# A change to a kernel

A Trainium2 kernel in Tile for eight cores. Each change is traced through the code before it is run; then its result is given, and at the end why.

## The reference

~~~python
import numpy as np
import jax
import jax.numpy as jnp
def _softmax(x, axis=-1):
    return jax.nn.softmax(x, axis=axis)
def _gelu(x):
    return jax.nn.gelu(x, approximate=True)
def _silu(x):
    return jax.nn.silu(x)
def _sigmoid(x):
    return jax.nn.sigmoid(x)
def _layernorm(x, axis=-1, eps=1e-05):
    m = jnp.mean(x, axis=axis, keepdims=True)
    v = jnp.var(x, axis=axis, keepdims=True)
    return (x - m) / jnp.sqrt(v + eps)
def _scatter_add(tgt, idx, src, axis=0):
    return tgt.at[idx].add(src)
def _segment_sum(src, seg, n):
    return jax.ops.segment_sum(src, seg, n)
kernel_name = 'mk_sandwich_d1_jaxref_r8_deb0f5'
def setup_float32(seed: int=0):
    np.random.seed(seed)
    _w = jnp.asarray
    def _L0_attn_setup():
        import jax, jax.numpy as jnp
        import numpy as np
        B, S, H = (4, 512, 128)
        GAMMA = 0.96875
        def decay_mask(seq_len, gamma, dtype=jnp.float32):
            i = jnp.arange(seq_len)[:, None]
            j = jnp.arange(seq_len)[None, :]
            exp = (i - j).astype(dtype)
            return jnp.where(i >= j, jnp.power(jnp.asarray(gamma, dtype), exp), jnp.zeros((), dtype))
        key = jax.random.key(0)
        ks = jax.random.split(key, 6)
        sc = 1.0 / np.sqrt(H)
        return {'x': jax.random.normal(ks[0], (B, S, H), dtype=jnp.float32), 'Wq': jax.random.normal(ks[1], (H, H), dtype=jnp.float32) * sc, 'bq': jax.random.normal(ks[2], (H,), dtype=jnp.float32) * 0.01, 'Wk': jax.random.normal(ks[3], (H, H), dtype=jnp.float32) * sc, 'bk': jax.random.normal(ks[4], (H,), dtype=jnp.float32) * 0.01, 'Wv': jax.random.normal(ks[5], (H, H), dtype=jnp.float32) * sc}
    _L0_attn_in = _L0_attn_setup()
    def _L0_ffn_setup():
        import jax, jax.numpy as jnp
        import numpy as np
        D_IN, D_HID = (128, 512)
        def _ternary(key, shape):
            return jax.random.randint(key, shape, -1, 2).astype(jnp.float32)
        def _tlin(x, w, s):
            return jnp.einsum('bsi,oi->bso', x, w) * s
        key = jax.random.key(0)
        ks = jax.random.split(key, 12)
        inv = lambda fan: 1.0 / np.sqrt(fan).astype(np.float32)
        return {'x': jax.random.normal(ks[0], (4, 256, D_IN), dtype=jnp.float32), 'w1_w': _ternary(ks[1], (D_HID, D_IN)), 'w1_s': jax.random.uniform(ks[2], (D_HID,), dtype=jnp.float32) * inv(D_IN), 'w2_w': _ternary(ks[3], (D_HID, D_IN)), 'w2_s': jax.random.uniform(ks[4], (D_HID,), dtype=jnp.float32) * inv(D_IN), 'h1_w': _ternary(ks[5], (D_HID, D_HID)), 'h1_s': jax.random.uniform(ks[6], (D_HID,), dtype=jnp.float32) * inv(D_HID), 'h2_w': _ternary(ks[7], (D_HID, D_HID)), 'h2_s': jax.random.uniform(ks[8], (D_HID,), dtype=jnp.float32) * inv(D_HID), 'w3_w': _ternary(ks[9], (D_IN, D_HID)), 'w3_s': jax.random.uniform(ks[10], (D_IN,), dtype=jnp.float32) * inv(D_HID)}
    _L0_ffn_in = _L0_ffn_setup()
    _d = {'L0_attn_x': _L0_attn_in['x'], 'L0_attn_Wq': _L0_attn_in['Wq'], 'L0_attn_bq': _L0_attn_in['bq'], 'L0_attn_Wk': _L0_attn_in['Wk'], 'L0_attn_bk': _L0_attn_in['bk'], 'L0_attn_Wv': _L0_attn_in['Wv'], 'L0_ffn_w1_w': _L0_ffn_in['w1_w'], 'L0_ffn_w1_s': _L0_ffn_in['w1_s'], 'L0_ffn_w2_w': _L0_ffn_in['w2_w'], 'L0_ffn_w2_s': _L0_ffn_in['w2_s'], 'L0_ffn_h1_w': _L0_ffn_in['h1_w'], 'L0_ffn_h1_s': _L0_ffn_in['h1_s'], 'L0_ffn_h2_w': _L0_ffn_in['h2_w'], 'L0_ffn_h2_s': _L0_ffn_in['h2_s'], 'L0_ffn_w3_w': _L0_ffn_in['w3_w'], 'L0_ffn_w3_s': _L0_ffn_in['w3_s']}
    _x0 = _d['L0_attn_x']
    _d['L0_attn_x'] = jax.random.normal(jax.random.fold_in(jax.random.key(0), 1), (8, 1024, 128), dtype=_x0.dtype)
    del _x0
    return _d
def reference_float32(L0_attn_x, L0_attn_Wq, L0_attn_bq, L0_attn_Wk, L0_attn_bk, L0_attn_Wv, L0_ffn_w1_w, L0_ffn_w1_s, L0_ffn_w2_w, L0_ffn_w2_s, L0_ffn_h1_w, L0_ffn_h1_s, L0_ffn_h2_w, L0_ffn_h2_s, L0_ffn_w3_w, L0_ffn_w3_s):
    def _L0_attn_ref(x, Wq, bq, Wk, bk, Wv):
        import jax, jax.numpy as jnp
        import numpy as np
        B, S, H = (4, 512, 128)
        GAMMA = 0.96875
        def decay_mask(seq_len, gamma, dtype=jnp.float32):
            i = jnp.arange(seq_len)[:, None]
            j = jnp.arange(seq_len)[None, :]
            exp = (i - j).astype(dtype)
            return jnp.where(i >= j, jnp.power(jnp.asarray(gamma, dtype), exp), jnp.zeros((), dtype))
        seq_len = x.shape[1]
        q = jnp.einsum('bsh,oh->bso', x, Wq) + bq
        k = jnp.einsum('bsh,oh->bso', x, Wk) + bk
        v = jnp.einsum('bsh,oh->bso', x, Wv)
        D = decay_mask(seq_len, GAMMA, x.dtype)
        scores = jnp.einsum('bqh,bkh->bqk', q, k) * D[None]
        return jnp.einsum('bqk,bkh->bqh', scores, v)
    def _L0_ffn_ref(x, w1_w, w1_s, w2_w, w2_s, h1_w, h1_s, h2_w, h2_s, w3_w, w3_s):
        import jax, jax.numpy as jnp
        import numpy as np
        D_IN, D_HID = (128, 512)
        def _ternary(key, shape):
            return jax.random.randint(key, shape, -1, 2).astype(jnp.float32)
        def _tlin(x, w, s):
            return jnp.einsum('bsi,oi->bso', x, w) * s
        h = jax.nn.silu(_tlin(x, w1_w, w1_s)) * _tlin(x, w2_w, w2_s)
        h = jax.nn.gelu(_tlin(h, h1_w, h1_s), approximate=False)
        h = jax.nn.gelu(_tlin(h, h2_w, h2_s), approximate=False)
        return _tlin(h, w3_w, w3_s)
    x = L0_attn_x
    x = x + _layernorm(_L0_attn_ref(_layernorm(x, axis=-1), L0_attn_Wq, L0_attn_bq, L0_attn_Wk, L0_attn_bk, L0_attn_Wv), axis=-1)
    x = x + _layernorm(_L0_ffn_ref(_layernorm(x, axis=-1), L0_ffn_w1_w, L0_ffn_w1_s, L0_ffn_w2_w, L0_ffn_w2_s, L0_ffn_h1_w, L0_ffn_h1_s, L0_ffn_h2_w, L0_ffn_h2_s, L0_ffn_w3_w, L0_ffn_w3_s), axis=-1)
    return x
_drawn_inputs = setup_float32
def setup_float32(seed=0):
    import zlib
    import numpy as np
    out = dict(_drawn_inputs(seed))
    spreads = {}
    factors = {'L0_attn_bq': 6.818, 'L0_attn_bk': 8.0}
    for name, (base, spread) in spreads.items():
        noise = np.random.default_rng([zlib.crc32(name.encode()), seed]).standard_normal(out[name].shape)
        drawn = base * np.exp(spread * noise) if base else spread * noise
        out[name] = jnp.asarray(drawn.astype(out[name].dtype))
    for name, factor in factors.items():
        out[name] = (out[name] * factor).astype(out[name].dtype)
    return out
def setup_inputs():
    return {k: jnp.asarray(v).astype(jnp.bfloat16) for k, v in setup_float32(0).items()}
def reference(**inputs):
    out = reference_float32(**{k: v.astype(jnp.float32) for k, v in inputs.items()})
    return jax.tree.map(lambda v: v.astype(jnp.bfloat16), out)
~~~

## The kernel

This version passes the check below. Lines that stand in the diff are not repeated here, as marked.

~~~python
# ... lines 1 to 224 stand in the diff
~~~

## The check

Each version is built for the chip and then run in the instruction-level simulator with its race detector on. The run must end, and the outputs must be finite and agree with the reference within bounds. A version can fail by a data race, a semaphore race, a deadlock, NaN or inf, wrong values, a read of memory that it has not written, or a refusal by the build. The simulator fills memory that was never written with NaN and refuses most reads of bytes that still belong to an earlier tile. Tile gives a tile its slot at its first write; tiles of one tag take their slots in the order in which the code first writes them, while other ready work may be reordered; a deadlock over slots is found when the kernel is built.

## Change 1, to the kernel above

~~~diff
--- before.py
+++ after.py
@@ -1,224 +1,428 @@
 import numpy as np
+import ml_dtypes
 from concourse import mybir
 BF = mybir.dt.bfloat16
 F32 = mybir.dt.float32
 AF = mybir.ActivationFunctionType
 OP = mybir.AluOpType
+ET = mybir.EngineType
 GAMMA = 0.96875
 EPS = 1e-5
 def input_shard_spec():
     return {"L0_attn_x": (("core_a", "core_b", "hbm"), None, None)}
 def kernel(tc, ins, outs):
     nc = tc.nc
+    PE, ACT, DVE, POOL = nc.tensor, nc.scalar, nc.vector, nc.gpsimd
     out = outs[0]
     x_d = ins["L0_attn_x"][0]
     p = np.arange(128)
-    t = np.arange(2)
-    pos = 2 * p[:, None] + t[None, :]
+    pos = 2 * p[:, None] + np.arange(2)[None, :]
     colpos = pos.T.reshape(256)
     g = np.float64(GAMMA)
-    qdec = np.broadcast_to(g ** colpos, (128, 256))
-    mask = (g ** (-pos))[:, :, None] * (colpos[None, None, :] >= pos[:, :, None])
-    kdec = np.stack([g ** (-(256.0 * q + pos)) for q in range(4)], axis=1).reshape(128, 8)
-    ident = np.eye(128)
-    cent = np.eye(128) - 1.0 / 128.0
-    cst_np = np.concatenate([qdec, mask.reshape(128, 512), kdec], axis=1).astype(np.float32)
-    cst_d = nc.inline_tensor(cst_np, name="cst")
-    import ml_dtypes
-    idc_d = nc.inline_tensor(np.concatenate([ident, cent], axis=1).astype(ml_dtypes.bfloat16), name="idc")
+    causal = (colpos[None, None, :] >= pos[:, :, None]).reshape(128, 512)
+    idc_np = np.concatenate([np.eye(128), np.eye(128) - 1.0 / 128.0], axis=1)
+    idc_d = nc.inline_tensor(idc_np.astype(ml_dtypes.bfloat16), name="idc")
+    msk_d = nc.inline_tensor(causal.astype(ml_dtypes.bfloat16), name="msk")
+    cst_d = nc.inline_tensor(np.concatenate([g ** pos, EPS * g ** (-2.0 * pos)], axis=1).astype(np.float32), name="cst")
     with (
         tc.sbuf_pool(name="const", bufs=1) as cp,
-        tc.sbuf_pool(name="work", bufs=2) as wp,
-        tc.psum_pool(name="pmm", bufs=4) as pmm,
-        tc.psum_pool(name="ptp", bufs=2) as ptp,
+        tc.sbuf_pool(name="work", bufs=4) as wp,
+        tc.psum_pool(name="pmm", bufs=5) as pmm,
         tc.psum_pool(name="pac", bufs=1) as pac,
+        tc.manual_schedule(engines={ET.PE, ET.Activation, ET.DVE, ET.Pool}),
     ):
+        def mm():
+            return pmm.tile([128, 512], F32, name="mm")
         every = [cp.tile([128, 8, 2, 128], BF, name=f"every{q}") for q in range(4)]
+        x_sb = cp.tile([128, 8, 128], BF, name="x_sb")
+        xv = x_d.rearrange("(q p t) h -> p q t h", q=4, p=128)
+        xs = x_sb[:].rearrange("p (q t) h -> p q t h", t=2)
+        wn = cp.tile([128, 3, 128], BF, name="wn")
+        xT = [cp.tile([128, 1, 512], BF, name=f"xT{h}") for h in range(2)]
+        idc = cp.tile([128, 2, 128], BF, name="idc")
+        msk = cp.tile([128, 512], BF, name="msk")
+        cst = cp.tile([128, 4], F32, name="cst")
+        brep = cp.tile([128, 2, 128], BF, name="brep")
+        srow = cp.tile([17, 128], BF, name="srow")
+        w12T = cp.tile([128, 2, 512], BF, name="w12T")
+        hT = [cp.tile([128, 4, 512], BF, name=f"hT{i}") for i in range(2)]
+        w3n = cp.tile([128, 512], BF, name="w3n")
+        sy = nc.sync
+        sy.dma_start(out=wn[:, 0, :], in_=ins["L0_attn_Wq"][:, :])
+        POOL.dma_start(out=idc[:], in_=idc_d[:, :].rearrange("p (a b) -> p a b", a=2))
+        sy.dma_start(out=xs[:, 0:2], in_=xv[:, 0:2])
+        sy.dma_start(out=wn[:, 1, :], in_=ins["L0_attn_Wk"][:, :])
+        sy.dma_start_transpose(out=xT[0][:], in_=x_d[0:512, :])
+        POOL.dma_start(out=wn[:, 2, :], in_=ins["L0_attn_Wv"][:, :])
+        POOL.dma_start(out=brep[:, 1, :], in_=ins["L0_attn_bk"].rearrange("(o h) -> o h", o=1).broadcast_to([128, 128]))
+        POOL.dma_start(out=brep[:, 0, :], in_=ins["L0_attn_bq"].rearrange("(o h) -> o h", o=1).broadcast_to([128, 128]))
+        sy.dma_start(out=msk[:], in_=msk_d[:, :])
+        POOL.dma_start(out=cst[:], in_=cst_d[:, :])
+        sy.dma_start(out=xs[:, 2:4], in_=xv[:, 2:4])
+        sy.dma_start_transpose(out=xT[1][:], in_=x_d[512:1024, :])
+        sy.dma_start_transpose(out=w12T[:, 0:1, :], in_=ins["L0_ffn_w1_w"][:, :])
+        sy.dma_start_transpose(out=w12T[:, 1:2, :], in_=ins["L0_ffn_w2_w"][:, :])
+        for i, n in enumerate(("w1_s", "w2_s", "h1_s", "h2_s")):
+            POOL.dma_start(out=srow[4 * i:4 * i + 4, :], in_=ins["L0_ffn_" + n].rearrange("(m p) -> m p", m=4))
+        POOL.dma_start(out=srow[16:17, :], in_=ins["L0_ffn_w3_s"].rearrange("(m p) -> m p", m=1))
+        sy.dma_start_transpose(out=hT[0][:], in_=ins["L0_ffn_h1_w"][:, :])
+        sy.dma_start(out=w3n[:], in_=ins["L0_ffn_w3_w"][:, :])
+        sy.dma_start_transpose(out=hT[1][:], in_=ins["L0_ffn_h2_w"][:, :])
+        ID, CE = idc[:, 0, :], idc[:, 1, :]
+        GPOS, EPSG = cst[:, 0:2], cst[:, 2:4]
+        mh = cp.tile([128, 4], F32, name="mh")
+        epst = cp.tile([128, 1], F32, name="epst")
+        jk = cp.tile([128, 4], F32, name="jk")
+        DVE.memset(epst[:], EPS)
+        DVE.memset(mh[:], -0.5)
+        ACT.activation(jk[:, 0:1], epst[:], AF.Sqrt)
+        def rstd_act(dst, var, bias):
+            sd = wp.tile([128, 2], F32, name="rs_sd")
+            ACT.activation(sd[:], var, AF.Sqrt, bias=bias)
+            DVE.reciprocal(dst, sd[:])
+            return sd
+        def rstd_pool(dst, var, eps_add=None):
+            n = var.shape[1]
+            if eps_add is not None:
+                tmp = wp.tile([128, 2], F32, name="rs_tmp")
+                POOL.tensor_scalar(tmp[:, :n], var, eps_add[0], eps_add[1], OP.mult, OP.add)
+                var = tmp[:, :n]
+            POOL.tensor_tensor(dst, var, mh[:, :n], OP.pow)
+        wT = cp.tile([128, 3, 128], BF, name="wT")
+        w1 = cp.tile([128, 3, 128], BF, name="w1")
+        ps_w = [None, None]
+        def prep_stage1():
+            ps_w[0] = mm()
+            for i in range(2):
+                PE.matmul(ps_w[0][:, 128 * i:128 * i + 128], lhsT=wn[:, i, :], rhs=ID, start=True, stop=True)
+            ACT.activation(w1[:, 0:2].rearrange("p a b -> p (a b)"), ps_w[0][:, :256], AF.Copy)
+        def prep_stage2():
+            ps_w[1] = mm()
+            PE.matmul(ps_w[1][:, 0:256], lhsT=CE, rhs=w1[:, 0:2].rearrange("p a b -> p (a b)"), start=True, stop=True)
+            ACT.activation(wT[:, 0:2].rearrange("p a b -> p (a b)"), ps_w[1][:, :256], AF.Copy)
+        def prep_v1():
+            PE.matmul(ps_w[0][:, 256:384], lhsT=wn[:, 2, :], rhs=CE, start=True, stop=True)
+            ACT.activation(w1[:, 2, :], ps_w[0][:, 256:384], AF.Copy)
+        def prep_v2():
+            PE.matmul(ps_w[1][:, 256:384], lhsT=CE, rhs=w1[:, 2, :], start=True, stop=True)
+            ACT.activation(wT[:, 2, :], ps_w[1][:, 256:384], AF.Copy)
+        x1 = cp.tile([128, 8, 128], F32, name="x1")
+        x1nT = [cp.tile([128, 512], BF, name=f"x1nT{h}") for h in range(2)]
+        Sps = pac.tile([128, 128], F32, name="Sps")
+        pa = pac.tile([128, 4, 128], F32, name="pa")
+        tps = pac.tile([128, 4, 256], BF, name="tps")
+        Q = [dict() for _ in range(4)]
+        def T(q, key, shape, dt=F32):
+            Q[q][key] = t = cp.tile(shape, dt, name=f"{key}_{q}")
+            return t
+        def stats(q, key, src):
+            st = wp.tile([128, 2, 6], F32, name=key + "_st")
+            ag = T(q, key, [128, 2, 2])
+            for t in range(2):
+                DVE.bn_stats(st[:, t, :], src[:, 2 * q + t, :])
+            for t in range(2):
+                DVE.bn_aggr(ag[:, t, :], st[:, t, :])
+        def ln1_sd(q):
+            sd = T(q, "sd", [128, 2])
+            ACT.activation(sd[:], Q[q]["l1"][:, :, 1], AF.Sqrt, bias=epst[:])
+        def ln1_diag(q, split):
+            dg = T(q, "dg", [128, 2, 128], BF)
+            sd = Q[q]["sd"]
+            DVE.tensor_scalar(dg[:, 0, :], ID, sd[:, 0:1], None, OP.mult)
+            if split:
+                ACT.activation(dg[:, 1, :], ID, AF.Copy, scale=sd[:, 1:2])
+            else:
+                DVE.tensor_scalar(dg[:, 1, :], ID, sd[:, 1:2], None, OP.mult)
+        def ln1_small(q):
+            var = Q[q]["l1"][:, :, 1]
+            vs = T(q, "vs", [128, 2])
+            ep = T(q, "ep", [128, 2])
+            DVE.scalar_tensor_tensor(vs[:], var, EPS, GPOS, OP.add, OP.mult)
+            DVE.reciprocal(vs[:], vs[:])
+            DVE.scalar_tensor_tensor(ep[:], var, EPS, EPSG, OP.add, OP.mult)
+        def xcols(q, t=None):
+            v = xT[q // 2][:, 0, 256 * (q % 2):256 * (q % 2) + 256].rearrange("h (p t) -> h t p", t=2)
+            return v if t is None else v[:, t, :]
+        def qk_mm(q):
+            ps = Q[q]["pqk"] = mm()
+            for i, w in enumerate((1, 0)):
+                PE.matmul(ps[:, 256 * i:256 * i + 256].rearrange("h (t p) -> h t p", t=2), lhsT=wT[:, w, :], rhs=xcols(q), start=True, stop=False, skip_group_check=True)
+        def qk_bias(q):
+            ps, dg = Q[q]["pqk"], Q[q]["dg"]
+            for i, w in enumerate((1, 0)):
+                PE.matmul(ps[:, 256 * i:256 * i + 256], lhsT=brep[:, w, :], rhs=dg[:].rearrange("p a b -> p (a b)"), start=False, stop=True, skip_group_check=True)
+        def qk_evac(q, eng=(0, 1)):
+            kT, qT = T(q, "kT", [128, 256], BF), T(q, "qT", [128, 256], BF)
+            for i, d in enumerate((kT, qT)):
+                src = Q[q]["pqk"][:, 256 * i:256 * i + 256]
+                if eng[i] == 0:
+                    ACT.activation(d[:], src, AF.Copy)
+                else:
+                    DVE.tensor_copy(d[:], src)
+        def kv_mm(q):
+            ps = Q[q]["pkv"] = mm()
+            for t in range(2):
+                o = 256 * t
+                if q < 3:
+                    PE.matmul(ps[:, o:o + 256], lhsT=xcols(q, t), rhs=wT[:, 1:3, :].rearrange("p a b -> p (a b)"), start=True, stop=False, skip_group_check=True)
+                    PE.matmul(ps[:, o:o + 128], lhsT=Q[q]["dg"][:, t, :], rhs=brep[:, 1, :], start=False, stop=True, skip_group_check=True)
+                else:
+                    PE.matmul(ps[:, o + 128:o + 256], lhsT=xcols(q, t), rhs=wT[:, 2, :], start=True, stop=True)
+        def v_evac(q, dve=False):
+            v = T(q, "v", [128, 2, 128], BF)
+            for t in range(2):
+                src, vs = Q[q]["pkv"][:, 256 * t + 128:256 * t + 256], Q[q]["vs"][:, t:t + 1]
+                if dve:
+                    DVE.tensor_scalar(v[:, t, :], src, vs, None, OP.mult)
+                else:
+                    ACT.activation(v[:, t, :], src, AF.Copy, scale=vs)
+        def kn_evac(q, dve=False):
+            kn = T(q, "kn", [128, 2, 128], BF)
+            src = Q[q]["pkv"][:].rearrange("p (t a) -> p t a", t=2)[:, :, 0:128]
+            sc = float(GAMMA ** (-256 * q))
+            if dve:
+                DVE.tensor_scalar(kn[:], src, sc, None, OP.mult)
+            else:
+                ACT.activation(kn[:], src, AF.Copy, scale=sc)
+        def scores(q):
+            ps = Q[q]["psc"] = mm()
+            for t in range(2):
+                PE.matmul(ps[:, 256 * t:256 * t + 256], lhsT=Q[q]["kT"][:, 128 * t:128 * t + 128], rhs=Q[q]["qT"][:], start=True, stop=True)
+        def mask(q):
+            s = T(q, "sc", [128, 2, 256], BF)
+            DVE.tensor_tensor(s[:].rearrange("p a b -> p (a b)"), Q[q]["psc"][:], msk[:], OP.mult)
+        def state(q):
+            for t in range(2):
+                PE.matmul(Sps[:], lhsT=Q[q]["kn"][:, t, :], rhs=Q[q]["v"][:, t, :], start=(q == 0 and t == 0), stop=(t == 1), skip_group_check=True)
+        def snap(q, dve=False):
+            S = T(q, "S", [128, 128], BF)
+            sc = float(GAMMA ** (256 * (q + 1)))
+            if dve:
+                DVE.tensor_scalar(S[:], Sps[:], sc, None, OP.mult)
+            else:
+                ACT.activation(S[:], Sps[:], AF.Copy, scale=sc)
+        def pv(q):
+            s, v = Q[q]["sc"], Q[q]["v"]
+            for t in range(2):
+                cs = slice(128 * t, 128 * t + 128)
+                o = pa[:, 2 * (q % 2) + t, :]
+                PE.matmul(o, lhsT=s[:, 0, cs], rhs=v[:, 0, :], start=True, stop=False)
+                PE.matmul(o, lhsT=s[:, 1, cs], rhs=v[:, 1, :], start=False, stop=(q == 0))
+                if q > 0:
+                    PE.matmul(o, lhsT=Q[q]["qT"][:, cs], rhs=Q[q - 1]["S"][:], start=False, stop=True)
+        def squares(q):
+            ss = T(q, "ss", [128, 2])
+            junk = wp.tile([128, 128], BF, name="junk")
+            for t in range(2):
+                ACT.activation(junk[:], pa[:, 2 * (q % 2) + t, :], AF.Square, accum_out=ss[:, t:t + 1])
+        def ra(q, pool):
+            va, r = T(q, "va", [128, 2]), T(q, "ra", [128, 2])
+            DVE.scalar_tensor_tensor(va[:], Q[q]["ss"][:], 1.0 / 128.0, Q[q]["ep"][:], OP.mult, OP.add)
+            if pool:
+                rstd_pool(r[:], va[:])
+            else:
+                rstd_act(r[:], va[:], 0.0)
+        def resid1(q):
+            for t in range(2):
+                c = 2 * q + t
+                DVE.scalar_tensor_tensor(x1[:, c, :], pa[:, c % 4, :], Q[q]["ra"][:, t:t + 1], x_sb[:, c, :], OP.mult, OP.add)
+        def r2(q, pool):
+            r = T(q, "r2", [128, 2])
+            if pool:
+                rstd_pool(r[:], Q[q]["l2"][:, :, 1], (1.0, EPS))
+            else:
+                return rstd_act(r[:], Q[q]["l2"][:, :, 1], epst[:])
+        def xn2(q):
+            xn = T(q, "xn", [128, 2, 128], BF)
+            for t in range(2):
+                DVE.tensor_scalar(xn[:, t, :], x1[:, 2 * q + t, :], Q[q]["l2"][:, t, 0:1], Q[q]["r2"][:, t:t + 1], OP.subtract, OP.mult)
+        def xn2_T(q):
+            for t in range(2):
+                PE.transpose(tps[:, q, 128 * t:128 * t + 128], Q[q]["xn"][:, t, :], ID)
+        def xn2_evac(q):
+            DVE.tensor_copy(x1nT[q // 2][:, 256 * (q % 2):256 * (q % 2) + 256], tps[:, q, :])
+        scol = cp.tile([128, 17], F32, name="scol")
+        w3s = cp.tile([128, 512], BF, name="w3s")
+        w3T = cp.tile([128, 4, 128], BF, name="w3T")
+        def scales():
+            ps = mm()
+            PE.matmul(ps[:, 0:17], lhsT=srow[:], rhs=idc[0:17, 0, 0:17], start=True, stop=True)
+            DVE.tensor_copy(scol[:], ps[:, 0:17])
+        def w3_scale():
+            DVE.tensor_scalar(w3s[:], w3n[:], scol[:, 16:17], None, OP.mult)
+        def w3_T():
+            ps = mm()
+            for kt in range(4):
+                PE.matmul(ps[:, 128 * kt:128 * kt + 128], lhsT=w3s[:, 128 * kt:128 * kt + 128], rhs=CE, start=True, stop=True)
+            ACT.activation(w3T[:].rearrange("p a b -> p (a b)"), ps[:], AF.Copy)
+        prep_stage1()
+        stats(0, "l1", x_sb)
+        prep_stage2()
+        ln1_sd(0)
+        ln1_diag(0, True)
+        stats(1, "l1", x_sb)
+        qk_mm(0)
+        qk_bias(0)
+        ln1_sd(1)
+        qk_evac(0)
+        prep_v1()
+        prep_v2()
+        ln1_diag(1, False)
+        ln1_small(0)
+        scores(0)
+        mask(0)
+        kv_mm(0)
+        qk_mm(1)
+        qk_bias(1)
+        v_evac(0)
+        qk_evac(1)
+        kn_evac(0)
+        pv(0)
+        scores(1)
+        ln1_small(1)
+        mask(1)
+        squares(0)
+        kv_mm(1)
+        v_evac(1)
+        state(0)
+        snap(0)
+        ra(0, False)
+        pv(1)
+        resid1(0)
+        squares(1)
+        stats(0, "l2", x1)
+        ra(1, False)
+        r2(0, False)
+        resid1(1)
+        xn2(0)
+        xn2_T(0)
+        stats(1, "l2", x1)
+        kn_evac(1)
+        state(1)
+        snap(1)
+        sd = r2(1, False)
+        xn2_evac(0)
+        stats(2, "l1", x_sb)
+        ln1_sd(2)
+        stats(3, "l1", x_sb)
+        ln1_sd(3)
+        xn2(1)
+        xn2_T(1)
+        xn2_evac(1)
+        ACT.activation(jk[:, 1:2], Q[3]["sd"][:, 0:1], AF.Silu)
+        scales()
         with tc.collective(
             replica_groups=[list(range(8))], shared_outs=[e[:] for e in every], sems=4
         ) as cc:
-            x_sb = cp.tile([128, 8, 128], BF, name="x_sb")
-            xv = x_d.rearrange("(q p t) h -> p q t h", q=4, p=128)
-            for q in range(4):
-                nc.sync.dma_start(out=x_sb[:, 2 * q:2 * q + 2, :], in_=xv[:, q])
-            idc = cp.tile([128, 2, 128], BF, name="idc")
-            nc.scalar.dma_start(out=idc[:], in_=idc_d[:, :].rearrange("p (a b) -> p a b", a=2))
-            ID, CE = idc[:, 0, :], idc[:, 1, :]
-            wqkv = cp.tile([128, 3, 128], BF, name="wqkv")
-            for i, n in enumerate(("Wq", "Wk", "Wv")):
-                nc.scalar.dma_start(out=wqkv[:, i, :], in_=ins["L0_attn_" + n][:, :])
-            cst = cp.tile([128, 776], F32, name="cst")
-            nc.scalar.dma_start(out=cst[:], in_=cst_d[:, :])
-            vecb = cp.tile([128, 19], BF, name="vecb")
-            nc.gpsimd.dma_start(out=vecb[:, 0:1], in_=ins["L0_attn_bq"][:].rearrange("(p o) -> p o", o=1))
-            nc.gpsimd.dma_start(out=vecb[:, 1:2], in_=ins["L0_attn_bk"][:].rearrange("(p o) -> p o", o=1))
-            nc.gpsimd.dma_start(out=vecb[:, 2:3], in_=ins["L0_ffn_w3_s"][:].rearrange("(p o) -> p o", o=1))
-            for i, n in enumerate(("w1_s", "w2_s", "h1_s", "h2_s")):
-                nc.gpsimd.dma_start(out=vecb[:, 3 + 4 * i:7 + 4 * i], in_=ins["L0_ffn_" + n][:].rearrange("(p m) -> p m", m=4))
-            w12n = cp.tile([128, 2, 4, 128], BF, name="w12n")
-            nc.sync.dma_start(out=w12n[:, 0], in_=ins["L0_ffn_w1_w"].rearrange("(p m) i -> p m i", m=4))
-            nc.sync.dma_start(out=w12n[:, 1], in_=ins["L0_ffn_w2_w"].rearrange("(p m) i -> p m i", m=4))
-            h1n = cp.tile([128, 4, 512], BF, name="h1n")
-            nc.sync.dma_start(out=h1n[:], in_=ins["L0_ffn_h1_w"].rearrange("(p m) i -> p m i", m=4))
-            h2n = cp.tile([128, 4, 512], BF, name="h2n")
-            nc.sync.dma_start(out=h2n[:], in_=ins["L0_ffn_h2_w"].rearrange("(p m) i -> p m i", m=4))
-            w3n = cp.tile([128, 512], BF, name="w3n")
-            nc.sync.dma_start(out=w3n[:], in_=ins["L0_ffn_w3_w"][:, :])
-            vec = cp.tile([128, 19], F32, name="vec")
-            nc.gpsimd.tensor_copy(vec[:], vecb[:])
-            bq, bk, s3 = vec[:, 0:1], vec[:, 1:2], vec[:, 2:3]
+            G = [cp.tile([128, 4, 512], BF, name=f"g{h}") for h in range(2)]
+            U1 = [cp.tile([128, 4, 512], BF, name=f"u1{h}") for h in range(2)]
+            U2 = [cp.tile([128, 4, 512], BF, name=f"u2{h}") for h in range(2)]
             def scl(i, m):
-                return vec[:, 3 + 4 * i + m:4 + 4 * i + m]
-            QDEC = cst[:, 0:256]
-            MASK = cst[:, 256:768]
-            KDEC = cst[:, 768:776]
-            mh = cp.tile([128, 8], F32, name="mh")
-            nc.gpsimd.memset(mh[:], -0.5)
-            def rstd(dst, var, n, scale=None):
-                tmp = wp.tile([128, 8], F32, name="rs_tmp", bufs=4)
-                if scale is None:
-                    nc.gpsimd.tensor_scalar(tmp[:, :n], var, EPS, None, OP.add)
-                else:
-                    nc.gpsimd.tensor_scalar(tmp[:, :n], var, scale, EPS, OP.mult, OP.add)
-                nc.gpsimd.tensor_tensor(dst, tmp[:, :n], mh[:, :n], OP.pow)
-            wT = cp.tile([128, 3, 128], BF, name="wT")
-            ps = pmm.tile([128, 512], F32, name="mm")
-            for i in range(3):
-                nc.tensor.matmul(ps[:, 128 * i:128 * i + 128], lhsT=wqkv[:, i, :], rhs=(CE if i == 2 else ID), start=True, stop=True)
-            nc.scalar.activation(wT[:].rearrange("p a b -> p (a b)"), ps[:, :384], AF.Copy)
-            xn = cp.tile([128, 8, 128], BF, name="xn")
-            xnT = cp.tile([128, 4, 256], BF, name="xnT")
-            def layernorm_T(src, dst, dstT, q):
-                st = wp.tile([128, 2, 6], F32, name="ln_st", bufs=3)
-                ag = wp.tile([128, 2, 2], F32, name="ln_ag", bufs=3)
-                rs = wp.tile([128, 2], F32, name="ln_rs", bufs=3)
-                for tt in range(2):
-                    nc.vector.bn_stats(st[:, tt, :], src[:, 2 * q + tt, :])
-                    nc.vector.bn_aggr(ag[:, tt, :], st[:, tt, :])
-                rstd(rs[:], ag[:, :, 1], 2)
-                for tt in range(2):
-                    nc.vector.tensor_scalar(dst[:, 2 * q + tt, :], src[:, 2 * q + tt, :], ag[:, tt, 0:1], rs[:, tt:tt + 1], OP.subtract, OP.mult)
-                pt = ptp.tile([128, 1024], BF, name="tp")
-                for tt in range(2):
-                    nc.tensor.transpose(pt[:, 128 * tt:128 * tt + 128], dst[:, 2 * q + tt, :], ID)
-                nc.vector.tensor_copy(dstT, pt[:, :256])
-            x1 = cp.tile([128, 8, 128], F32, name="x1")
-            x1n = cp.tile([128, 8, 128], BF, name="x1n")
-            x1nT = [cp.tile([128, 512], BF, name=f"x1nT{h}") for h in range(2)]
-            Sps = pac.tile([128, 128], F32, name="Sps")
-            S_sb = None
-            for q in range(4):
-                layernorm_T(x_sb, xn, xnT[:, q, :], q)
-                pq = pmm.tile([128, 512], F32, name="mm")
-                nc.tensor.matmul(pq[:, 0:256], lhsT=wT[:, 0, :], rhs=xnT[:, q, :], start=True, stop=True)
-                nc.tensor.matmul(pq[:, 256:512], lhsT=wT[:, 1, :], rhs=xnT[:, q, :], start=True, stop=True)
-                qT = wp.tile([128, 256], BF, name="qT")
-                kT = wp.tile([128, 256], BF, name="kT")
-                nc.vector.scalar_tensor_tensor(qT[:], pq[:, 0:256], bq, QDEC, OP.add, OP.mult)
-                nc.scalar.activation(kT[:], pq[:, 256:512], AF.Identity, bias=bk)
-                pv = pmm.tile([128, 512], F32, name="mm")
-                for tt in range(2):
-                    nc.tensor.matmul(pv[:, 128 * tt:128 * tt + 128], lhsT=xnT[:, q, 128 * tt:128 * tt + 128], rhs=wT[:, 2, :], start=True, stop=True)
-                v = wp.tile([128, 2, 128], BF, name="v")
-                nc.scalar.activation(v[:].rearrange("p a b -> p (a b)"), pv[:, :256], AF.Copy)
-                psc = pmm.tile([128, 512], F32, name="mm")
-                for tt in range(2):
-                    nc.tensor.matmul(psc[:, 256 * tt:256 * tt + 256], lhsT=kT[:, 128 * tt:128 * tt + 128], rhs=qT[:], start=True, stop=True)
-                sc = wp.tile([128, 2, 256], BF, name="sc")
-                nc.vector.tensor_tensor(sc[:].rearrange("p a b -> p (a b)"), psc[:], MASK, OP.mult)
-                pa = pac.tile([128, 2, 128], F32, name="pa")
-                for tt in range(2):
-                    cs = slice(128 * tt, 128 * tt + 128)
-                    if q > 0:
-                        nc.tensor.matmul(pa[:, tt, :], lhsT=qT[:, cs], rhs=S_sb[:], start=True, stop=False)
-                    nc.tensor.matmul(pa[:, tt, :], lhsT=sc[:, 0, cs], rhs=v[:, 0, :], start=(q == 0), stop=False)
-                    nc.tensor.matmul(pa[:, tt, :], lhsT=sc[:, 1, cs], rhs=v[:, 1, :], start=False, stop=True)
-                if q < 3:
-                    pk = ptp.tile([128, 1024], BF, name="tp")
-                    kn = wp.tile([128, 2, 128], BF, name="kn")
-                    for tt in range(2):
-                        nc.tensor.transpose(pk[:, 128 * tt:128 * tt + 128], kT[:, 128 * tt:128 * tt + 128], ID)
-                    for tt in range(2):
-                        nc.vector.tensor_scalar(kn[:, tt, :], pk[:, 128 * tt:128 * tt + 128], KDEC[:, 2 * q + tt:2 * q + tt + 1], None, OP.mult)
-                    for tt in range(2):
-                        nc.tensor.matmul(Sps[:], lhsT=kn[:, tt, :], rhs=v[:, tt, :], start=(q == 0 and tt == 0), stop=(tt == 1), skip_group_check=True)
-                    S_sb = wp.tile([128, 128], BF, name="S_sb")
-                    nc.scalar.activation(S_sb[:], Sps[:], AF.Copy, scale=float(GAMMA ** (256 * (q + 1))))
-                ss = wp.tile([128, 2], F32, name="ss", bufs=3)
-                ra = wp.tile([128, 2], F32, name="ra", bufs=3)
+                return scol[:, 4 * i + m:4 * i + m + 1]
+            def gate(h, m):
+                p1, p2 = mm(), mm()
+                PE.matmul(p1[:], lhsT=w12T[:, 0, 128 * m:128 * m + 128], rhs=x1nT[h][:], start=True, stop=True)
+                PE.matmul(p2[:], lhsT=w12T[:, 1, 128 * m:128 * m + 128], rhs=x1nT[h][:], start=True, stop=True)
+                sl = wp.tile([128, 512], BF, name="sl")
+                ACT.activation(sl[:], p1[:], AF.Silu, scale=scl(0, m))
+                DVE.scalar_tensor_tensor(G[h][:, m, :], p2[:], scl(1, m), sl[:], OP.mult, OP.mult)
+                if m == 3:
+                    ACT.activation(jk[:, 2 + h:3 + h], sl[:, 0:1], AF.Gelu)
+            def hidden(i, h, m0, c0=0, n=512):
+                src, dst = (G, U1) if i == 0 else (U1, U2)
+                ps = [mm(), mm()]
+                for kt in range(4):
+                    for j in range(2):
+                        m = m0 + j
+                        PE.matmul(ps[j][:, :n], lhsT=hT[i][:, kt, 128 * m:128 * m + 128], rhs=src[h][:, kt, c0:c0 + n], start=(kt == 0), stop=(kt == 3))
+                for j in range(2):
+                    m = m0 + j
+                    ACT.activation(dst[h][:, m, c0:c0 + n], ps[j][:, :n], AF.Gelu, scale=scl(2 + i, m))
+            def w3_mm(q):
+                u2 = U2[q // 2]
+                pf = Q[q]["pf"] = mm()
+                for t in range(2):
+                    c = 256 * (q % 2) + 128 * t
+                    for kt in range(4):
+                        PE.matmul(pf[:, 128 * t:128 * t + 128], lhsT=u2[:, kt, c:c + 128], rhs=w3T[:, kt, :], start=(kt == 0), stop=(kt == 3))
+            def fin(q):
+                pf = Q[q]["pf"]
+                ss, rf = T(q, "ssf", [128, 2]), T(q, "rf", [128, 2])
                 junk = wp.tile([128, 128], BF, name="junk")
-                for tt in range(2):
-                    nc.scalar.activation(junk[:], pa[:, tt, :], AF.Square, accum_out=ss[:, tt:tt + 1])
-                rstd(ra[:], ss[:], 2, scale=1.0 / 128.0)
-                for tt in range(2):
-                    nc.vector.scalar_tensor_tensor(x1[:, 2 * q + tt, :], pa[:, tt, :], ra[:, tt:tt + 1], x_sb[:, 2 * q + tt, :], OP.mult, OP.add)
-                layernorm_T(x1, x1n, x1nT[q // 2][:, 256 * (q % 2):256 * (q % 2) + 256], q)
-            w12T = cp.tile([128, 2, 4, 128], BF, name="w12T")
-            for i in range(2):
-                pt = ptp.tile([128, 1024], BF, name="tp")
-                for m in range(4):
-                    nc.tensor.transpose(pt[:, 128 * m:128 * m + 128], w12n[:, i, m, :], ID)
-                nc.vector.tensor_copy(w12T[:, i].rearrange("p a b -> p (a b)"), pt[:, :512])
-            hT = []
-            for i, hn in enumerate((h1n, h2n)):
-                ht = cp.tile([128, 4, 4, 128], BF, name=f"hT{i}")
-                for m2 in range(2):
-                    pt = ptp.tile([128, 1024], BF, name="tp")
-                    for mm in range(2):
-                        m = 2 * m2 + mm
-                        for kt in range(4):
-                            o = 512 * mm + 128 * kt
-                            nc.tensor.transpose(pt[:, o:o + 128], hn[:, m, kt::4], ID)
-                    nc.vector.tensor_copy(ht[:, 2 * m2:2 * m2 + 2].rearrange("p a b c -> p (a b c)"), pt[:])
-                hT.append(ht)
-            w3s = cp.tile([128, 512], BF, name="w3s")
-            nc.vector.tensor_scalar(w3s[:], w3n[:], s3, None, OP.mult)
-            w3T = cp.tile([128, 4, 128], BF, name="w3T")
-            ps = pmm.tile([128, 512], F32, name="mm")
-            for kt in range(4):
-                nc.tensor.matmul(ps[:, 128 * kt:128 * kt + 128], lhsT=w3s[:, kt::4], rhs=CE, start=True, stop=True)
-            nc.vector.tensor_copy(w3T[:].rearrange("p a b -> p (a b)"), ps[:])
-            gs, u1, u2 = [], [], []
-            for h in range(2):
-                gt = cp.tile([128, 4, 512], BF, name=f"g{h}")
-                gs.append(gt)
-                for m in range(4):
-                    p1 = pmm.tile([128, 512], F32, name="mm")
-                    nc.tensor.matmul(p1[:], lhsT=w12T[:, 0, m, :], rhs=x1nT[h][:], start=True, stop=True)
-                    p2 = pmm.tile([128, 512], F32, name="mm")
-                    nc.tensor.matmul(p2[:], lhsT=w12T[:, 1, m, :], rhs=x1nT[h][:], start=True, stop=True)
-                    sl = wp.tile([128, 512], BF, name="sl")
-                    nc.scalar.activation(sl[:], p1[:], AF.Silu, scale=scl(0, m))
-                    nc.vector.scalar_tensor_tensor(gt[:, m, :], p2[:], scl(1, m), sl[:], OP.mult, OP.mult)
-            def hidden(src, i, name):
-                res = []
-                for h in range(2):
-                    ut = cp.tile([128, 4, 512], BF, name=f"{name}{h}")
-                    res.append(ut)
-                    for m in range(4):
-                        ps = pmm.tile([128, 512], F32, name="mm")
-                        for kt in range(4):
-                            nc.tensor.matmul(ps[:], lhsT=hT[i][:, m, kt, :], rhs=src[h][:, kt, :], start=(kt == 0), stop=(kt == 3))
-                        nc.scalar.activation(ut[:, m, :], ps[:], AF.Gelu, scale=scl(2 + i, m))
-                return res
-            u1 = hidden(gs, 0, "u1")
-            u2 = hidden(u1, 1, "u2")
-            o_sb = [cp.tile([128, 2, 128], BF, name=f"o{q}") for q in range(4)]
-            for q in range(4):
-                h = q // 2
-                pf = pmm.tile([128, 512], F32, name="mm")
-                for tt in range(2):
-                    c = 256 * (q % 2) + 128 * tt
-                    for kt in range(4):
-                        nc.tensor.matmul(pf[:, 128 * tt:128 * tt + 128], lhsT=u2[h][:, kt, c:c + 128], rhs=w3T[:, kt, :], start=(kt == 0), stop=(kt == 3))
-                ss = wp.tile([128, 2], F32, name="ss", bufs=3)
-                rf = wp.tile([128, 2], F32, name="ra", bufs=3)
-                junk = wp.tile([128, 128], BF, name="junk")
-                for tt in range(2):
-                    nc.scalar.activation(junk[:], pf[:, 128 * tt:128 * tt + 128], AF.Square, accum_out=ss[:, tt:tt + 1])
-                rstd(rf[:], ss[:], 2, scale=1.0 / 128.0)
-                for tt in range(2):
-                    nc.vector.scalar_tensor_tensor(o_sb[q][:, tt, :], pf[:, 128 * tt:128 * tt + 128], rf[:, tt:tt + 1], x1[:, 2 * q + tt, :], OP.mult, OP.add)
-                inc = cc.remote_dma_broadcast_einops(every[q][:], o_sb[q][:], remote_sem=cc.sems[q], repeat="R p t h -> S p R t h")
+                for t in range(2):
+                    ACT.activation(junk[:], pf[:, 128 * t:128 * t + 128], AF.Square, accum_out=ss[:, t:t + 1])
+                rstd_pool(rf[:], ss[:], (1.0 / 128.0, EPS))
+                o_sb = T(q, "o", [128, 2, 128], BF)
+                for t in range(2):
+                    DVE.scalar_tensor_tensor(o_sb[:, t, :], pf[:, 128 * t:128 * t + 128], rf[:, t:t + 1], x1[:, 2 * q + t, :], OP.mult, OP.add)
+            def send(q):
+                inc = cc.remote_dma_broadcast_einops(every[q][:], Q[q]["o"][:], remote_sem=cc.sems[q], repeat="R p t h -> S p R t h")
                 cc.wait_inc(cc.sems[q], inc, acquire=[every[q][:]])
-                nc.sync.dma_start(out=out.rearrange("r (q p t) h -> p q r t h", q=4, p=128)[:, q], in_=every[q][:])
+                sy.dma_start(out=out.rearrange("r (q p t) h -> p q r t h", q=4, p=128)[:, q], in_=every[q][:])
+            for m in range(4):
+                gate(0, m)
+            ln1_diag(2, False)
+            ln1_diag(3, False)
+            ln1_small(2)
+            ln1_small(3)
+            qk_mm(2)
+            qk_bias(2)
+            qk_evac(2, (1, 1))
+            hidden(0, 0, 0)
+            kv_mm(2)
+            v_evac(2, True)
+            scores(2)
+            mask(2)
+            kn_evac(2, True)
+            qk_mm(3)
+            qk_bias(3)
+            qk_evac(3, (1, 1))
+            hidden(0, 0, 2)
+            kv_mm(3)
+            v_evac(3, True)
+            scores(3)
+            mask(3)
+            pv(2)
+            state(2)
+            snap(2, True)
+            squares(2)
+            ra(2, True)
+            hidden(1, 0, 0)
+            pv(3)
+            squares(3)
+            ra(3, True)
+            resid1(2)
+            stats(2, "l2", x1)
+            r2(2, True)
+            resid1(3)
+            stats(3, "l2", x1)
+            r2(3, True)
+            w3_scale()
+            w3_T()
+            xn2(2)
+            hidden(1, 0, 2)
+            xn2_T(2)
+            xn2_evac(2)
+            xn2(3)
+            w3_mm(0)
+            xn2_T(3)
+            xn2_evac(3)
+            for m in range(4):
+                gate(1, m)
+            w3_mm(1)
+            fin(0)
+            send(0)
+            fin(1)
+            send(1)
+            hidden(0, 1, 0)
+            hidden(0, 1, 2)
+            hidden(1, 1, 0, 0, 256)
+            hidden(1, 1, 2, 0, 256)
+            hidden(1, 1, 0, 256, 256)
+            w3_mm(2)
+            fin(2)
+            hidden(1, 1, 2, 256, 256)
+            send(2)
+            w3_mm(3)
+            fin(3)
+            send(3)
~~~

### Trace

1. The hunks in diff order.
   - Constants: `causal` mask as bf16 `msk`, `cst` holding g^pos and EPS·g^(-2·pos), `idc` unchanged in content.
   - Pools: `work` bufs 4, `pmm` bufs 5, `pac` bufs 1 (tiles `Sps`, `pa`, `tps`), `ptp` removed, `manual_schedule` on four engines.
   - Loads: x, w1, w2, h1, h2 by `dma_start_transpose` on `sy`; `brep` broadcast biases; `srow` 17 rows.
   - Helpers: `rstd_act`, `rstd_pool`, the weight prep, and per-quarter functions `stats` to `xn2_evac`.
   - Projections: `qk_mm`, `qk_bias` and `kv_mm` accumulate a bias inside PSUM.
   - Attention: `scores`, `mask`, `state`, `snap`, `pv`, `squares`, `resid1`.
   - FFN: `scales`, `w3_T`, `gate`, `hidden`, `w3_mm`, `fin`, `send`, interleaved by hand.

2. PSUM space. An `mm` tile is 512 fp32, 2048 bytes, one bank; five of them make 5 banks. `Sps` pads to one bank, `pa` is 4·128·4 = 2048 bytes, `tps` is 4·256·2 = 2048 bytes. The total is 8 of 8 banks, so it fits.

3. Do the `mm` slots deadlock under a fixed engine order? The early first writes are ps_w0, ps_w1, pqk0, psc0, pkv0, and then pqk1 as the sixth. `prep_v1` and `prep_v2` finish with ps_w0 and ps_w1 before `kv_mm(0)`, so slots are free. pkv1 lives until `kn_evac(1)`, which stands before `scales()`. The longest later life is pf0, from `w3_mm(0)` past four `gate(1, m)` calls to `fin(0)`. Slots come from a free pool, so four others remain while a gate takes two; `w3_mm(1)` takes one more before `fin(0)`. At every first write, some slot has all its accessors earlier in the program. Closed.

4. Are the weight operands right? `ps_w[0]` gets `wn[:, i, :].T @ ID`, which is W^T with h on partitions; `lhsT=CE` then centres over h. V is multiplied by `CE` on the output side first and then centred. `wT[:, w, :]` as lhsT therefore gives W·C·x with outputs on partitions. `brep` index 1 is bk and index 0 is bq, matching `wT` index 1 for Wk and 0 for Wq. Names and contents agree.

5. Does dropping the rstd on q, k and v keep the mathematics? The raw k and v each carry a factor sd. `vs` is 1/((var+EPS)·g^pos), which removes sd² and supplies g^(-pos) of the key. The query's missing factor is a positive row scale that the following layernorm removes, with `ep` = (var+EPS)·EPS·g^(-2·pos) as its matching epsilon. `kn` takes g^(-256q) and `S` takes g^(256(q+1)), so quarter 1 sees key decay relative to its own origin. This holds if the biases enter as sd·b, which `dg` = diag(sd) supplies.

6. Do those biases really add? `qk_mm(q)` issues, for i = 0 then i = 1, `PE.matmul(ps[:, 256 * i:256 * i + 256]..., start=True, stop=False, skip_group_check=True)`. `qk_bias(q)` later issues the two matmuls with `start=False` on the same two ranges. Both halves lie in one `mm` tile, that is, one 2 KiB bank, on all 128 partitions. The first trip, q = 0:
   - i = 0, start: bits of the bank cleared, columns 0–255 written with Wk·C·x, bits 0–255 set.
   - i = 1, start: the Trainium skill's PSUM page says a first matmul clears the bits over the whole bank on the quadrants written, not only over its own columns. Bits 0–255 become clear, columns 256–511 are written and set. The data in 0–255 stays.
   - bias i = 0, no start: bits 0–255 are clear, so the output overwrites. Columns 0–255 become sd·bk alone.
   - bias i = 1, no start: bits 256–511 are set, so it adds. The q half is correct.

7. Could something between restore the bits? Between `qk_mm(0)` and `qk_bias(0)` there is no call at all, and the same pair is adjacent for q = 1, 2 and 3. PE completes matmuls in issue order, as the TensorE page states, so the four steps occur in that order every time. `skip_group_check=True` silences the check on open groups and changes no bit. The suspicion stands for every quarter.

8. What follows from it? `kT` is then sd[s]·bk[o], with no dependence on the token except the scale. `scores` computes kT^T·qT, so every within-quarter score is sd_k·(bk·q') in place of k'·q'. The state path uses `kn` from `kv_mm`, which is a different place. The values are finite: nothing unwritten is read, and `ra` takes the root of a non-negative sum plus a positive `ep`. Quarter 0 has only within-quarter scores, so its attention output is a wrong mixture of v that the layernorm brings to unit size; the error is of the order of the data.

9. Does `kv_mm` share the fault? For t = 0 it writes 0–255 with start and immediately adds the bias onto 0–127 while those bits are set. The start for t = 1 clears bits only after the t = 0 group is complete. It closes. `state` starts once, at q = 0 and t = 0, and `Sps` is alone in its bank, so its running sum keeps its bits. In `pv` each of the four columns' groups finishes before the next one starts. `hidden` interleaves two groups, but `ps[0]` and `ps[1]` are separate tiles, hence separate banks.

10. Reuse of `pa`: `pv(2)` overwrites columns 0 and 1 after `resid1(0)`, and `pv(3)` overwrites 2 and 3 after `resid1(1)`; Tile orders each pair. `pv(2)` reads S of quarter 1, made by `snap(1)`; `pv(3)` reads that of `snap(2)`, which stands before it.

11. Other legality: Pool touches only SBUF (`mh`, variances, `ss`); transposes write bf16 into a bf16 tile; each DVE op takes at most one PSUM tensor. All DMA transposes stand on one queue. `send` waits on its own `cc.sems[q]` for each q, as before. No race or refusal shows in these lines.

12. Weighing: the fault in steps 6–8 is certain on every schedule, raises no error and gives finite numbers. Nothing found earlier stops the run. The forecast is that the run ends with outputs far from the reference.

Verdict before the run: it gives wrong values (chance of passing: 8 in 100).

### Result

The version gave wrong values.

~~~text
AssertionError: relative error 9.293785e-01 > 2e-2
assert 0.9293784945039709 < 0.02
~~~

## Trying a fix

Steps 6 to 8 found this fault. The message's relative error 9.293785e-01 against 2e-2 is their finite wrong values: in `qk_mm`, the `start=True` at i = 1 clears columns 0–255's bits, so `qk_bias` replaces the key product. One start per bank must remain; `kv_mm`, `pv` and `state` need no change.

~~~diff
--- before.py
+++ after.py
@@ -147,5 +147,5 @@
             ps = Q[q]["pqk"] = mm()
             for i, w in enumerate((1, 0)):
-                PE.matmul(ps[:, 256 * i:256 * i + 256].rearrange("h (t p) -> h t p", t=2), lhsT=wT[:, w, :], rhs=xcols(q), start=True, stop=False, skip_group_check=True)
+                PE.matmul(ps[:, 256 * i:256 * i + 256].rearrange("h (t p) -> h t p", t=2), lhsT=wT[:, w, :], rhs=xcols(q), start=(i == 0), stop=False, skip_group_check=True)
         def qk_bias(q):
             ps, dg = Q[q]["pqk"], Q[q]["dg"]
~~~

The i = 0 matmul clears the bank and sets bits 0–255. The i = 1 matmul finds bits 256–511 clear, overwrites there and sets them, and both bias matmuls then add. No tile, slot or order changes. The new reliance is that a matmul without start overwrites where bits are clear, which the simulator follows. The remaining risk is a second numerical slip hidden behind this error, such as in a transposed weight layout or in bf16 rounding. Chance of passing: 88 in 100.

The patched version passed the check.

The pass confirms that the bias now adds and that no second fault exceeded the bound; the patched version was not run on a chip. The patch cures the fault and gives up nothing of the change. "One start per bank must remain" is too strong: `kv_mm` issues two starts in one bank safely, because the first half is finished, so finishing each half of `qk_mm` before the next start would also do. No other place needs mending.

## Why change 1 failed

The PSUM page gives the deciding rule: a first matmul clears the written-bits of the whole bank on the quadrants it writes, and leaves the data. A later matmul with `start=False` overwrites where the bit is clear.

Before the change each half was a single matmul with `start=True, stop=True`, and VectorE or ScalarE added the bias during evacuation, so no open sum could lose its bits. A chip would be harmed alike: the page reports this overwrite as measured on trn2, with no error raised.

The trace in hindsight. The forecast was right. Step 6 decided it, by following the bits of one bank through the four matmuls; step 7 showed that the order is fixed for every quarter, and step 8 that the result stays finite.

The slot count of step 3 holds when recounted: pf0 sees nine later first writes before `fin(0)`, eight from the gates and one from `w3_mm(1)`, while pkv1 sees none before `kn_evac(1)`. The failing run had already settled that doubt, since a deadlock over slots is found at the build and that run got as far as comparing values.

The pass of the patched version supports the scaling of step 5 within the check's bound.

To carry over. When a change issues a start in a PSUM bank while another group on the same quadrants of that bank still has a `start=False` matmul to come, follow the written-bits of the whole bank through each start, above all where `skip_group_check=True` silences the check on open groups.
